# A change to a kernel

A Trainium2 kernel in Tile for eight cores. Each change is traced through the code before it is run; then its result is given, and at the end why.

## The inputs

From the reference program:

~~~python
kernel_name = 'mk_sandwich_d1_jaxref_r4_1d79c3'
_drawn_inputs = setup_float32
def setup_float32(seed: int=0):
    np.random.seed(seed)
    _w = jnp.asarray
    def _L0_attn_setup():
        import jax, jax.numpy as jnp
        import numpy as np
        B, S, D = (4, 512, 256)
        DK, DV = (256, 256)
        key = jax.random.key(0)
        ks = jax.random.split(key, 5)
        x = jax.random.normal(ks[0], (B, S, D), dtype=jnp.float32)
        scale = 1.0 / np.sqrt(D)
        Wq = jax.random.normal(ks[1], (D, DK), dtype=jnp.float32) * scale
        Wk = jax.random.normal(ks[2], (D, DK), dtype=jnp.float32) * scale
        Wv = jax.random.normal(ks[3], (D, DV), dtype=jnp.float32) * scale
        Wo = jax.random.normal(ks[4], (DV, DV), dtype=jnp.float32) * (1.0 / np.sqrt(DV))
        return {'x': x, 'Wq': Wq, 'Wk': Wk, 'Wv': Wv, 'Wo': Wo}
    _L0_attn_in = _L0_attn_setup()
    def _L0_ffn_setup():
        import jax, jax.numpy as jnp
        import numpy as np
        NUM_OPS, B, T, D = (8, 8, 128, 256)
        key = jax.random.key(0)
        k1, k2, k3, k4 = jax.random.split(key, 4)
        x = jax.random.normal(k1, (B, T, D), dtype=jnp.float32)
        W = jax.random.normal(k2, (NUM_OPS, D, D), dtype=jnp.float32) * 0.02
        b = jnp.zeros((NUM_OPS, D), dtype=jnp.float32)
        logits = 0.001 * jax.random.normal(k3, (NUM_OPS,), dtype=jnp.float32)
        u = jax.random.uniform(k4, (NUM_OPS,), dtype=jnp.float32, minval=1e-06, maxval=1.0 - 1e-06)
        return {'x': x, 'W': W, 'b': b, 'logits': logits, 'u': u}
    _L0_ffn_in = _L0_ffn_setup()
    _d = {'L0_attn_x': _L0_attn_in['x'], 'L0_attn_Wq': _L0_attn_in['Wq'], 'L0_attn_Wk': _L0_attn_in['Wk'], 'L0_attn_Wv': _L0_attn_in['Wv'], 'L0_attn_Wo': _L0_attn_in['Wo'], 'L0_ffn_W': _L0_ffn_in['W'], 'L0_ffn_b': _L0_ffn_in['b'], 'L0_ffn_logits': _L0_ffn_in['logits'], 'L0_ffn_u': _L0_ffn_in['u']}
    _x0 = _d['L0_attn_x']
    _d['L0_attn_x'] = jax.random.normal(jax.random.fold_in(jax.random.key(0), 1), (8, 1024, 256), dtype=_x0.dtype)
    del _x0
    return _d
def setup_float32(seed=0):
    import zlib
    import numpy as np
    out = dict(_drawn_inputs(seed))
    spreads = {'L0_ffn_b': (0.0, 0.1)}
    factors = {}
    for name, (base, spread) in spreads.items():
        noise = np.random.default_rng([zlib.crc32(name.encode()), seed]).standard_normal(out[name].shape)
        drawn = base * np.exp(spread * noise) if base else spread * noise
        out[name] = jnp.asarray(drawn.astype(out[name].dtype))
    for name, factor in factors.items():
        out[name] = (out[name] * factor).astype(out[name].dtype)
    return out
def setup_inputs():
    return {k: jnp.asarray(v).astype(jnp.bfloat16) for k, v in setup_float32(0).items()}
~~~

## The kernel

This version passes the check below.

~~~python
import ml_dtypes
import numpy as np
import concourse.bass as bass
from concourse import mybir
from concourse.libnrt import CoreAddress, get_dma_mask_from_physical, logical_to_physical_core_id
ALL = ("core_a", "core_b", "hbm")
F32 = mybir.dt.float32
BF = mybir.dt.bfloat16
AF = mybir.ActivationFunctionType
OP = mybir.AluOpType
AX = mybir.AxisListType
ENG = mybir.EngineType
EPS = 1e-5
NB = 8
BANKS = {'S': 3, 't': 2, 'u': 3}
VAR = 'COOOOOBB'
PLAN = """
bn_s 0; bn_s 1; w_tr 1 Wk; bn_a 0; bn_a 1; w_tr 0 Wq; w_cp 1 v; ln_l 0; bn_s 3; w_cp 0 s; bn_s 2; ln_e 0
c_sum wo 1 v; m_mm; h 1 p; bn_a 2; bn_a 3; c_sum wo 0 v; ln_l 1; h 0 v; ln_e 1; c_mean wo; w_tr 2 Wv
c_sub wo 0 v; h 3 p; m_cp s; h_tr 0; h 2 v; w_cp 2 v; pick 0; h_cp 0 s; b_mm 0; c_sub wo 1 v; pick 1; bn_s 5
h_tr 1; pick 2; b_sq; g_mm 0; pick 3; h_cp 1 v; vo_mm; pick 4; bn_s 4; g_cp 0 s; b_tot; pick 5; g_mm 1; bn_a 5
vo_cp s; b_th; fetch; bn_a 4; bn_s 6; s_mm 0 0 0; ln_l 2; g_cp 1 v; v_mm 0; ln_e 2; s_exp 0 0; h 4 v
s_mm 1 2 1; h 5 v; v_cp 0 s; bn_a 6; v_mm 1; bn_s 7; s_exp 1 2; bn_a 7; pv 0; h_tr 2; v_cp 1 s; mu2
s_mm 1 0 0; h_cp 2 v; mask 1; sq 0 s; c_sum wf 1 v; pv 1; s_exp 1 0; c_sum wf 0 v; r 0 p; g_mm 2; c_sum b 0 v
c_mean wf; ln_l 3; c_mean b; c_sub wf 0 p; c_sub wf 1 v; pv 2; sq 1 s; c_sub b 0 v; x1 0; ln_e 3; v_mm 2
sq 2 s; h 7 v; r 1 s; pv 3; h 6 v; r 2 p; g_cp 2 v; v_cp 2 s; wf_mm; sq 3 s; x1 2; h_tr 3; wf_cp s; x1_tr 0
r 3 p; x1 1; s_mm 2 2 0; var1 2 s; h_cp 3 v; s_mm 2 4 1; x1_cp 0 v; s_exp 2 2; var1 1 v; x1_tr 2; x1_sq 0 p
z 0; r1l 2; s_mm 2 0 0; x1_cp 2 v; s_exp 2 4; x1 3; r1 2; cv 0; r1l 1; z 2; mask 2; vm 0; s_exp 2 0; var1 3 v
x1_tr 3; g_mm 3; r1c 0; y 2; r1l 3; pv 4; r1 0; x1_cp 3 v; g_cp 3 s; sqy 2 v; x1_tr 1; y 0; r1 3; v_mm 3
r2 2 p; sq 4 s; x1_cp 1 s; sqy 0 v; z 3; r 4 p; v_cp 3 s; pv 5; oa 2; y 3; ob 2; r2 0 s; r1 1; sqy 3 v
s_mm 3 2 0; sq 5 s; send 2 0; oa 0; x1 4; r2 3 s; s_mm 3 0 0; ob 0; s_exp 3 2; oa 3; z 1; var1 4 v; r 5 p
s_exp 3 0; x1_tr 4; s_mm 3 6 1; x1_cp 4 v; send 0 1; r1l 4; x1 5; s_mm 3 4 0; s_exp 3 6; ob 3; y 1; x1_tr 5
r1 4; s_exp 3 4; z 4; mask 3; x1_cp 5 v; y 4; z 5; sqy 1 s; send 3 2; pv 7; var1 5 s; sqy 4 v; r2 1 p; r1l 5
r2 4 p; o 1; r1 5; pv 6; sq 7 s; y 5; send 1 3; oa 4; r 7 s; sqy 5 v; ob 4; sq 6 s; x1 7; r2 5 s; send 4 4
var1 7 v; dm 2; x1_tr 7; r 6 s; x1_cp 7 s; oa 5; x1 6; r1l 7; ob 5; dm 2; zn 7; sdc 7; ok 0; var1 6 s; rw 7
x1_tr 6; ok 1; sd 7 v; send 5 5; ok 2; x1_cp 6 v; zb 7; r1l 6; ok 3; sqz 7; zn 6; ok 4; ok 5; sdc 6; r2 7 s
rw 6; sd 6 s; on 7; dm 1; zb 6; sqz 6; send 7 6; r2 6 s; on 6; send 6 7
"""
R_MIN, R_MAX, LR_MIN = 1e-18, 1e18, 1e-6
SAFE = 87.0
SHIFT = 1.0 / 256
V_EXP = 37
SPLIT = 2
SEMS = ((0, 0), (1, 1), (2, 2), (3, 3), (4, 4), (5, 5), (6, 7), (8, 9))
S_OK, S_LOCAL, N_SEMS = 10, 11, 12
V_SCALE = 2.0 ** -V_EXP
def _eps_columns():
    total = 256 * EPS
    a = np.float32(np.sqrt(total) * 0.98).astype(ml_dtypes.bfloat16)
    b = np.float32(np.sqrt(total - float(a) ** 2)).astype(ml_dtypes.bfloat16)
    return float(a), float(b)
EC = _eps_columns()
def input_shard_spec():
    return {"L0_attn_x": (ALL, None, None)}
def kernel(tc, ins, outs):
    nc = tc.nc
    x, out = ins["L0_attn_x"], outs[0]
    with (
        tc.sbuf_pool(name="const", bufs=1) as cp,
        tc.psum_pool(name="ps_s", bufs=BANKS["S"]) as ps_s,
        tc.psum_pool(name="ps_t", bufs=BANKS["t"]) as ps_t,
        tc.psum_pool(name="ps_u", bufs=BANKS["u"]) as ps_u,
    ):
        def sb(shape, dtype, name):
            return cp.tile(shape, dtype, name=name)
        xv = x[0].rearrange("(i p) d -> p i d", p=128)
        x_sb = sb([128, NB, 258], BF, "x_sb")
        nc.vector.memset(x_sb[:, :, 256:257], 0.0)
        wsb = {n: sb([128, 2, 256], BF, n) for n in ("Wq", "Wk", "Wv", "Wo")}
        wv = {n: ins["L0_attn_" + n].rearrange("(c p) e -> p c e", p=128) for n in wsb}
        lu = sb([1, 2, 8], BF, "lu")
        order = [int(step.split()[1]) for step in PLAN.replace("\n", ";").split(";") if step.strip().startswith("send")]
        every = [None] * NB
        for pos, i in enumerate(order):
            m = 8 if SEMS[pos][0] == SEMS[pos][1] else 4
            every[i] = [sb([128, m, 256], BF, f"every{i}_{q}") for q in range(8 // m)]
        nc.scalar.preload_act_table_set("natural_log_exp_and_others")
        for n in ("x0", "Wk", "Wq", "x1", "Wo", "Wv", "x3", "x2"):
            if n[0] == "x":
                g = int(n[1])
                nc.sync.dma_start(out=x_sb[:, 2 * g:2 * g + 2, 0:256], in_=xv[:, 2 * g:2 * g + 2, :])
            else:
                nc.sync.dma_start(out=wsb[n][:], in_=wv[n])
        nc.sync.dma_start(out=lu[:, 0, :], in_=ins["L0_ffn_u"][None, :])
        nc.sync.dma_start(out=lu[:, 1, :], in_=ins["L0_ffn_logits"][None, :])
        warm = sb([128, 512], BF, "warm")
        nc.vector.memset(warm[:], 0.0)
        ident = sb([128, 128], BF, "ident")
        nc.gpsimd.memset(ident[:], 0.0)
        nc.gpsimd.affine_select(out=ident[:], in_=ident[:], compare_op=OP.not_equal, fill=1.0,
                                base=0, pattern=[[-1, 128]], channel_multiplier=1)
        neg = sb([128, 128], BF, "neg")
        nc.gpsimd.memset(neg[:], 0.0)
        nc.gpsimd.affine_select(out=neg[:], in_=neg[:], compare_op=OP.is_ge, fill=-1e30,
                                base=0, pattern=[[1, 128]], channel_multiplier=-1)
        cdiag = sb([128, 128], BF, "cdiag")
        coff = sb([128, 128], BF, "coff")
        nc.gpsimd.memset(cdiag[:], -1.0 / 256)
        nc.gpsimd.affine_select(out=cdiag[:], in_=cdiag[:], compare_op=OP.not_equal, fill=255.0 / 256,
                                base=0, pattern=[[-1, 128]], channel_multiplier=1)
        nc.gpsimd.memset(coff[:], -1.0 / 256)
        eps_t = sb([128, 1], F32, "eps_t")
        nc.vector.memset(eps_t[:], EPS)
        mh = sb([128, 1], F32, "mh")
        nc.vector.memset(mh[:], -0.5)
        v_sb = sb([128, NB, 258], BF, "v_sb")
        nc.vector.memset(v_sb[:, :, 256:257], EC[0] * V_SCALE)
        nc.vector.memset(v_sb[:, :, 257:258], EC[1] * V_SCALE)
        y_sb = sb([128, NB, 258], BF, "y_sb")
        nc.vector.memset(y_sb[:, :, 256:257], EC[0])
        nc.vector.memset(y_sb[:, :, 257:258], EC[1])
        wps = ps_s.tile([128, 512], F32, name="S")
        for _ in range(5):
            nc.tensor.matmul(wps[:], warm[:, 0:128], warm[:], start=True, stop=True)
        def dm(n):
            if "dm" not in T:
                T["dm"] = ps_s.tile([128, 512], F32, name="S")
            for _ in range(n):
                nc.tensor.matmul(T["dm"][:], warm[:, 0:128], warm[:], start=True, stop=True)
        def evac(eng, dst, src, scale=None):
            if eng == "v":
                if scale is None:
                    nc.vector.tensor_copy(out=dst, in_=src)
                else:
                    nc.vector.tensor_scalar(out=dst, in0=src, scalar1=scale, scalar2=None, op0=OP.mult)
            elif scale is None:
                nc.scalar.copy(out=dst, in_=src)
            else:
                nc.scalar.activation(out=dst, in_=src, func=AF.Copy, scale=scale)
        back = sb([128, 1], F32, "back")
        nc.vector.memset(back[:], float(V_EXP * np.log(2)))
        def rsqrt(eng, dst, src, key, v_exp=0):
            if eng == "p":
                nc.gpsimd.tensor_tensor(out=dst, in0=src, in1=mh[:], op=OP.pow)
            else:
                lv = sb([128, src.shape[1]], F32, "lv" + key)
                nc.scalar.activation(out=lv[:], in_=src, func=AF.Ln, scale=4.0 ** v_exp)
                nc.scalar.activation(out=dst, in_=lv[:], func=AF.Exp, scale=-0.5, bias=back[:] if v_exp else 0.0)
        wT = sb([128, 3, 2, 256], BF, "wT")
        m_sb = sb([128, 2, 256], BF, "m_sb")
        woc = sb([128, 2, 256], BF, "woc")
        wvo = sb([128, 2, 256], BF, "wvo")
        hT = sb([128, 2, 1024], BF, "hT")
        gT = sb([128, 2, 1024], BF, "gT")
        mv = sb([128, NB, 2], F32, "mv")
        r0 = sb([128, NB], F32, "r0")
        wf_raw = sb([128, 2, 256], BF, "wf_raw")
        b_raw = sb([128, 1, 256], BF, "b_raw")
        wfc = sb([128, 2, 256], BF, "wfc")
        wf = sb([128, 2, 258], BF, "wf")
        nc.vector.memset(wf[:, :, 256:258], 0.0)
        bcb = sb([128, 1, 258], BF, "bcb")
        nc.vector.memset(bcb[:, :, 256:257], EC[0])
        nc.vector.memset(bcb[:, :, 257:258], EC[1])
        pT = [sb([128, 2 * g + 2, 256], BF, f"pT{g}") for g in range(4)]
        x1s = sb([128, NB, 258], BF, "x1s")
        col = {n: sb([128, NB], F32, "c_" + n) for n in ("ssq", "r", "sq1", "r1", "sq2", "r2")}
        T = {}
        C = {"wo": (woc, wsb["Wo"][:]), "wf": (wfc, wf_raw[:]), "b": (bcb, b_raw[:])}
        def at(n, i):
            return col[n][:, i:i + 1]
        def w_tr(j, n):
            T["w", j] = pt = ps_t.tile([128, 2, 256], BF, name="t")
            for kc in range(2):
                for dc in range(2):
                    nc.tensor.transpose(pt[:, kc, dc * 128:(dc + 1) * 128],
                                        wsb[n][:, dc, kc * 128:(kc + 1) * 128], ident[:])
        def w_cp(j, e):
            evac(e, wT[:, j], T["w", j][:])
        def w_cph(j, q, e):
            evac(e, wT[:, j, q, :], T["w", j][:, q, :])
        def m_mm():
            T["m"] = pm = ps_s.tile([128, 2, 256], F32, name="S")
            for dc in range(2):
                for kc in range(2):
                    nc.tensor.matmul(pm[:, dc, :], wT[:, 0, kc, dc * 128:(dc + 1) * 128], wT[:, 1, kc, :],
                                     start=kc == 0, stop=kc == 1)
        def m_cph(q, e):
            evac(e, m_sb[:, q, :], T["m"][:, q, :], 1.0 / 16)
        def m_cp(e):
            evac(e, m_sb[:], T["m"][:], 1.0 / 16)
        bsum = sb([128, 1], F32, "bsum")
        theta = sb([128, 1], F32, "theta")
        ones = sb([128, 128], BF, "ones")
        nc.vector.memset(ones[:], 1.0)
        ones_f = sb([128, 128], F32, "ones_f")
        nc.vector.memset(ones_f[:], 1.0)
        shift = sb([128, 128], BF, "shift")
        nc.gpsimd.memset(shift[:], 0.0)
        nc.gpsimd.affine_select(out=shift[:], in_=shift[:], compare_op=OP.not_equal, fill=-SHIFT,
                                base=0, pattern=[[-1, 128]], channel_multiplier=1)
        def b_mm(_):
            T["b"] = pm = ps_s.tile([128, 2, 256], F32, name="S")
            for dc in range(2):
                for kc in range(2):
                    nc.tensor.matmul(pm[:, dc, :], m_sb[:, kc, dc * 128:(dc + 1) * 128], m_sb[:, kc, :],
                                     start=kc == 0, stop=False)
                nc.tensor.matmul(pm[:, dc, dc * 128:(dc + 1) * 128], ident[:], shift[:], start=False, stop=True)
        def b_sq():
            jk = sb([128, 512], BF, "jb")
            nc.scalar.activation(out=jk[:], in_=T["b"][:].rearrange("p c e -> p (c e)"), func=AF.Square,
                                 accum_out=bsum[:])
        def b_tot():
            T["bt"] = t = ps_t.tile([128, 1], F32, name="t")
            nc.tensor.matmul(t[:], ones_f[:], bsum[:], start=True, stop=True)
        def b_th():
            nc.vector.tensor_scalar(out=theta[:], in0=T["bt"][:], scalar1=((SAFE / 256) ** 2 - SHIFT) ** 2, scalar2=None, op0=OP.is_le)
        cs = {n: sb([128, 2], F32, "cs" + n) for n in C}
        cm = {n: sb([128, 2], F32, "cm" + n) for n in C}
        def c_sum(key, c, e):
            jk = sb([128, 256], BF, f"jc{key}{c}")
            eng = nc.vector if e == "v" else nc.gpsimd
            eng.tensor_scalar(out=jk[:], in0=C[key][1][:, c, :], scalar1=1.0, scalar2=None, op0=OP.mult,
                              op1=OP.add, accum_out=cs[key][:, c:c + 1])
        def c_mean(key, e="v"):
            n = C[key][1].shape[1]
            eng = nc.vector if e == "v" else nc.gpsimd
            eng.tensor_scalar(out=cm[key][:, 0:n], in0=cs[key][:, 0:n], scalar1=1.0 / 256, scalar2=None, op0=OP.mult)
        def c_sub(key, c, e):
            eng = nc.vector if e == "v" else nc.gpsimd
            eng.tensor_scalar(out=C[key][0][:, c, 0:256], in0=C[key][1][:, c, :], scalar1=cm[key][:, c:c + 1],
                              scalar2=None, op0=OP.subtract)
        def vo_mm():
            T["vo"] = pm = ps_s.tile([128, 2, 256], F32, name="S")
            for dc in range(2):
                for kc in range(2):
                    nc.tensor.matmul(pm[:, dc, :], wT[:, 2, kc, dc * 128:(dc + 1) * 128], woc[:, kc, :],
                                     start=kc == 0, stop=kc == 1)
        def vo_cp(e):
            evac(e, wvo[:], T["vo"][:])
        def bn_s(i):
            T["st", i] = st = sb([128, 6], F32, f"st{i}")
            nc.vector.bn_stats(out=st[:], in_=x_sb[:, i, 0:256])
        def bn_a(i):
            nc.vector.bn_aggr(out=mv[:, i, :], in_=T["st", i][:])
        def ln_l(g):
            T["lv", g] = lv = sb([128, 2, 1], F32, f"lv{g}")
            nc.scalar.activation(out=lv[:], in_=mv[:, 2 * g:2 * g + 2, 1:2], func=AF.Ln, bias=eps_t[:], scale=1.0)
        def ln_e(g):
            nc.scalar.activation(out=r0[:, 2 * g:2 * g + 2, None], in_=T["lv", g][:], func=AF.Exp, scale=-0.5)
        def h(i, e):
            T["h", i] = t = sb([128, 256], BF, f"h{i}")
            eng = nc.vector if e == "v" else nc.gpsimd
            eng.tensor_scalar(out=t[:], in0=x_sb[:, i, 0:256], scalar1=mv[:, i, 0:1], scalar2=r0[:, i:i + 1],
                              op0=OP.subtract, op1=OP.mult)
        def h_tr(g):
            T["hT", g] = tp = ps_t.tile([128, 2, 256], BF, name="t")
            for j in range(2):
                for dc in range(2):
                    nc.tensor.transpose(tp[:, dc, j * 128:(j + 1) * 128],
                                        T["h", 2 * g + j][:, dc * 128:(dc + 1) * 128], ident[:])
        def h_cp(g, e):
            evac(e, hT[:, :, g * 256:(g + 1) * 256], T["hT", g][:])
        def g_mm(g):
            T["G", g] = pg = ps_s.tile([128, 2, 256], F32, name="S")
            for ec in range(2):
                for dc in range(2):
                    nc.tensor.matmul(pg[:, ec, :], m_sb[:, dc, ec * 128:(ec + 1) * 128],
                                     hT[:, dc, g * 256:(g + 1) * 256], start=dc == 0, stop=dc == 1)
        def g_cp(g, e):
            evac(e, gT[:, :, g * 256:(g + 1) * 256], T["G", g][:], theta[:] if g else None)
        def v_mm(g):
            T["V", g] = pv = ps_s.tile([128, 2, 256], F32, name="S")
            for j in range(2):
                i = 2 * g + j
                for dc in range(2):
                    nc.tensor.matmul(pv[:, j, :], hT[:, dc, i * 128:(i + 1) * 128], wvo[:, dc, :],
                                     start=dc == 0, stop=dc == 1)
        def v_cp(g, e):
            evac(e, v_sb[:, 2 * g:2 * g + 2, 0:256], T["V", g][:], V_SCALE)
        def s_mm(g, j, later):
            T["S", g, j] = S = ps_s.tile([128, 2, 256], F32, name="S")
            diag = j == 2 * g
            for a in range(2):
                lo = 128 * a if diag else 0
                for dc in range(2):
                    nc.tensor.matmul(S[:, a, lo:256], hT[:, dc, (j + a) * 128:(j + a + 1) * 128],
                                     gT[:, dc, g * 256 + lo:(g + 1) * 256], start=dc == 0, stop=dc == 1 and (bool(later) or not diag))
                if diag and not later:
                    nc.tensor.matmul(S[:, a, lo:lo + 128], ident[:], neg[:], start=False, stop=True)
        def s_exp(g, j):
            S, t = T["S", g, j], pT[g]
            sc = 1.0 if g else theta[:]
            if j == 2 * g:
                nc.scalar.activation(out=t[:, j, :], in_=S[:, 0, :], func=AF.Exp, scale=sc)
                nc.scalar.activation(out=t[:, j + 1, 128:256], in_=S[:, 1, 128:256], func=AF.Exp, scale=sc)
            else:
                nc.scalar.activation(out=t[:, j:j + 2, :], in_=S[:], func=AF.Exp, scale=sc)
        def mask(g):
            for a in range(2):
                d = pT[g][:, 2 * g + a, a * 128:(a + 1) * 128]
                nc.gpsimd.affine_select(out=d, in_=d, compare_op=OP.is_ge, fill=0.0, base=0,
                                        pattern=[[1, 128]], channel_multiplier=-1)
        musq = sb([128, NB, 1], F32, "musq")
        ebias = sb([128, NB, 1], F32, "ebias")
        def mu2():
            nc.gpsimd.tensor_tensor(out=musq[:], in0=mv[:, :, 0:1], in1=mv[:, :, 0:1], op=OP.mult)
            nc.gpsimd.tensor_scalar(out=ebias[:], in0=musq[:], scalar1=-1.0, scalar2=EPS, op0=OP.mult, op1=OP.add)
        def x1_sq(i, e):
            T["qT", i] = t = sb([128, 2, 128], BF, f"qT{i}")
            eng = nc.vector if e == "v" else nc.gpsimd
            eng.tensor_tensor(out=t[:], in0=T["xT", i][:], in1=T["xT", i][:], op=OP.mult)
        def cv(i):
            T["cv", i] = t = ps_t.tile([128, 1], F32, name="t")
            for dc in range(2):
                nc.tensor.matmul(t[:], T["qT", i][:, dc, :], ones[:, 0:1], start=dc == 0, stop=dc == 1)
        def vm(i):
            nc.vector.scalar_tensor_tensor(out=at("sq1", i), in0=T["cv", i][:], scalar=1.0 / 256, in1=musq[:, i, :],
                                           op0=OP.mult, op1=OP.max)
        def r1c(i):
            T["lb", i] = lv = sb([128, 1], F32, f"lb{i}")
            nc.scalar.activation(out=lv[:], in_=at("sq1", i), func=AF.Ln, bias=ebias[:, i, :], scale=1.0)
        gi = sb([1, 8], mybir.dt.uint32, "gi")
        pk = [sb([1, 8], F32, f"g{q}") for q in range(5)]
        def pick(q):
            g1, g2, g3, g4, g5 = (t[:] for t in pk)
            if q == 0:
                nc.scalar.activation(out=g1, in_=lu[:, 0, :], func=AF.Ln)
            elif q == 1:
                nc.vector.tensor_scalar(out=g2, in0=g1, scalar1=-1.0, scalar2=1e-19, op0=OP.mult, op1=OP.max)
            elif q == 2:
                nc.scalar.activation(out=g3, in_=g2, func=AF.Ln)
            elif q == 3:
                nc.vector.tensor_tensor(out=g4, in0=lu[:, 1, :], in1=g3, op=OP.subtract)
            elif q == 4:
                nc.vector.max(out=g5, in_=g4)
            else:
                nc.vector.max_index(out=gi[:], in_max=g5, in_values=g4)
        def fetch():
            idx = nc.sync.value_load(gi[0:1, 0:1], min_val=0, max_val=7)
            nc.sync.dma_start(out=wf_raw[:],
                              in_=ins["L0_ffn_W"][bass.ds(idx, 1), :, :].rearrange("o (c p) e -> p (o c) e", p=128))
            nc.sync.dma_start(out=b_raw[:, 0, :], in_=ins["L0_ffn_b"][bass.ds(idx, 1), :].broadcast_to([128, 256]))
        def wf_mm():
            T["wf"] = pw = ps_s.tile([128, 2, 256], F32, name="S")
            for dc in range(2):
                for kc in range(2):
                    nc.tensor.matmul(pw[:, dc, :], cdiag[:] if dc == kc else coff[:], wfc[:, kc, :],
                                     start=kc == 0, stop=kc == 1)
        def wf_cp(e):
            evac(e, wf[:, :, 0:256], T["wf"][:])
        def pv(i):
            g, a = divmod(i, 2)
            T["u", i] = u = ps_u.tile([128, 258], F32, name="u")
            for t in range(i + 1):
                nc.tensor.matmul(u[:], pT[g][:, t, a * 128:(a + 1) * 128], v_sb[:, t, :], start=t == 0, stop=t == i)
        def sq(i, e):
            jk = sb([128, 258], BF, f"jk{i}")
            nc.scalar.activation(out=jk[:], in_=T["u", i][:], func=AF.Square, scale=1.0 / 16, accum_out=at("ssq", i))
        def r(i, e):
            rsqrt(e, at("r", i), at("ssq", i), f"a{i}", V_EXP)
        def x1(i):
            nc.vector.scalar_tensor_tensor(out=x1s[:, i, 0:257], in0=T["u", i][:, 0:257], scalar=at("r", i),
                                           in1=x_sb[:, i, 0:257], op0=OP.mult, op1=OP.add)
        def x1_tr(i):
            T["x", i] = tp = ps_t.tile([128, 2, 128], BF, name="t")
            for dc in range(2):
                nc.tensor.transpose(tp[:, dc, :], x1s[:, i, dc * 128:(dc + 1) * 128], ident[:])
        def x1_cp(i, e):
            T["xT", i] = t = sb([128, 2, 128], BF, f"x1T{i}")
            evac(e, t[:], T["x", i][:])
        def var1(i, e):
            T["v1", i] = e
            if e == "v":
                st = sb([128, 6], F32, f"st1{i}")
                nc.vector.bn_stats(out=st[:], in_=x1s[:, i, 0:256])
                T["mv1", i] = m = sb([128, 2], F32, f"mv1{i}")
                nc.vector.bn_aggr(out=m[:], in_=st[:])
            else:
                jk = sb([128, 256], BF, f"jl{i}")
                nc.scalar.activation(out=jk[:], in_=x1s[:, i, 0:256], func=AF.Square, bias=mv[:, i, 0:1], scale=-1.0,
                                     accum_out=at("sq1", i))
        def r1l(i):
            T["lb", i] = lv = sb([128, 1], F32, f"lb{i}")
            if T["v1", i] == "v":
                nc.scalar.activation(out=lv[:], in_=T["mv1", i][:, 1:2], func=AF.Ln, bias=eps_t[:], scale=1.0)
            else:
                nc.scalar.activation(out=lv[:], in_=at("sq1", i), func=AF.Ln, bias=eps_t[:], scale=1.0 / 256)
        def r1(i):
            nc.scalar.activation(out=at("r1", i), in_=T["lb", i][:], func=AF.Exp, scale=-0.5)
        def r1p(i):
            if T["v1", i] == "v":
                src = T["mv1", i][:, 1:2]
            else:
                src = at("sq1", i)
                nc.gpsimd.tensor_scalar(out=src, in0=src, scalar1=1.0 / 256, scalar2=None, op0=OP.mult)
            if VAR[i] == "B":
                T["sdc", i] = t = sb([128, 1], BF, f"sdc{i}")
                nc.gpsimd.tensor_scalar(out=t[:], in0=src, scalar1=EPS, scalar2=0.5, op0=OP.add, op1=OP.pow)
            else:
                nc.gpsimd.tensor_scalar(out=at("r1", i), in0=src, scalar1=EPS, scalar2=-0.5, op0=OP.add, op1=OP.pow)
        def z(i):
            T["z", i] = t = ps_u.tile([128, 256], F32, name="u")
            for dc in range(2):
                nc.tensor.matmul(t[:], T["xT", i][:, dc, :], wf[:, dc, 0:256], start=dc == 0, stop=dc == 1)
        def y(i):
            nc.vector.scalar_tensor_tensor(out=y_sb[:, i, 0:256], in0=T["z", i][:], scalar=at("r1", i),
                                           in1=bcb[:, 0, 0:256], op0=OP.mult, op1=OP.add)
        def sdc(i):
            T["sdc", i] = t = sb([128, 1], BF, f"sdc{i}")
            nc.scalar.activation(out=t[:], in_=T["lb", i][:], func=AF.Exp, scale=0.5)
        def rw(i):
            T["rw", i] = t = ps_t.tile([1, 128], F32, name="t")
            nc.tensor.matmul(t[:], T["sdc", i][:], ident[:], start=True, stop=True)
        def sd(i, e):
            T["sd", i] = t = sb([1, 128], BF, f"sd{i}")
            evac(e, t[:], T["rw", i][:])
        def zn(i):
            T["z", i] = t = ps_u.tile([128, 258], F32, name="u")
            for dc in range(2):
                nc.tensor.matmul(t[:], T["xT", i][:, dc, :], wf[:, dc, :], start=dc == 0, stop=False)
        def zb(i):
            nc.tensor.matmul(T["z", i][:], T["sd", i][:], bcb[0:1, 0, :], start=False, stop=True)
        def sqz(i):
            jk = sb([128, 258], BF, f"jm{i}")
            nc.scalar.activation(out=jk[:], in_=T["z", i][:], func=AF.Square, scale=1.0 / 16, accum_out=at("sq2", i))
        def on(i):
            nc.vector.scalar_tensor_tensor(out=every[i][0][:, 0, :], in0=T["z", i][:, 0:256], scalar=at("r2", i),
                                           in1=x1s[:, i, 0:256], op0=OP.mult, op1=OP.add)
        def sqy(i, e):
            jk = sb([128, 258], BF, f"jm{i}")
            if e == "v":
                nc.vector.tensor_tensor_reduce(out=jk[:], in0=y_sb[:, i, :], in1=y_sb[:, i, :], op0=OP.mult, op1=OP.add,
                                               scale=1.0 / 256, scalar=0.0, accum_out=at("sq2", i))
                return
            nc.scalar.activation(out=jk[:], in_=y_sb[:, i, :], func=AF.Square, scale=1.0 / 16, accum_out=at("sq2", i))
        def r2(i, e):
            rsqrt(e, at("r2", i), at("sq2", i), f"c{i}")
        def oa(i):
            T["oa", i] = t = sb([128, 256], BF, f"oa{i}")
            nc.vector.tensor_scalar(out=t[:], in0=y_sb[:, i, 0:256], scalar1=at("r2", i), scalar2=None, op0=OP.mult)
        def ob(i):
            nc.gpsimd.tensor_tensor(out=every[i][0][:, 0, :], in0=T["oa", i][:], in1=x1s[:, i, 0:256], op=OP.add)
        def o(i):
            nc.vector.scalar_tensor_tensor(out=every[i][0][:, 0, :], in0=y_sb[:, i, 0:256], scalar=at("r2", i),
                                           in1=x1s[:, i, 0:256], op0=OP.mult, op1=OP.add)
        def send(i, pos):
            cc = T["cc"]
            sems = SEMS[pos]
            m = 8 // len(every[i])
            for arm in tc.SwitchCoreId([ENG.Pool, ENG.SP], n=128):
                rank = arm.logical % 8
                me = logical_to_physical_core_id(arm.logical, 0)
                if rank:
                    to = logical_to_physical_core_id(arm.logical - rank, 0)
                    peer = CoreAddress.from_physical(to)
                    cc.remote_dma(every[i][rank // m][:, rank % m, :], every[i][0][:, 0, :],
                                  remote_sem=cc.sems[sems[rank // 4]], pid=peer.pnc, routing_id=peer.rid,
                                  dma_engine_mask=get_dma_mask_from_physical(me, to), local_sem=cc.sems[S_LOCAL])
                    if pos == NB - 1:
                        cc.wait_inc(cc.sems[S_LOCAL], NB * get_dma_mask_from_physical(me, to).bit_count(),
                                    acquire_for_writing=[e[0][:, 0, :] for e in every], block_collective=True)
                    continue
                inc = [get_dma_mask_from_physical(logical_to_physical_core_id(arm.logical + q, 0), me).bit_count()
                       for q in range(8)]
                cc.wait_entry_barrier(synchronizes=[e[:] for e in every[i]])
                if pos < NB - 1 and SEMS[pos + 1] == sems:
                    continue
                done = [q for q in range(pos + 1) if SEMS[q] == sems]
                for q, e in enumerate(every[i]):
                    cc.wait_inc(cc.sems[sems[q]], len(done) * sum(inc[max(q * m, 1):(q + 1) * m]),
                                acquire=[every[order[p]][q][:] for p in done])
                    for p in done:
                        rows = slice(order[p] * 128, (order[p] + 1) * 128)
                        for c, d in [(0, 4), (4, 8)] if p < SPLIT else [(0, m)]:
                            nc.sync.dma_start(
                                out=out[q * m + c:q * m + d, rows, :].rearrange("r p f -> p r f"),
                                in_=every[order[p]][q][:, c:d, :])
        okt = [sb([128, NB, 1], F32, f"ok{q}") for q in range(3)]
        okc = sb([128, 1], F32, "okc")
        okb = sb([128, 1], BF, "okb")
        ok_mine = sb([128, 2], F32, "ok_mine")
        nc.vector.memset(ok_mine[:], 0.0)
        ok_all = sb([128, 8, 2], F32, "ok_all")
        def ok(q):
            if q == 0:
                nc.vector.tensor_scalar(out=okt[0][:], in0=col["r"][:, :, None], scalar1=R_MIN, scalar2=theta[:],
                                        op0=OP.is_ge, op1=OP.mult)
            elif q == 1:
                nc.vector.scalar_tensor_tensor(out=okt[1][:], in0=col["r"][:, :, None], scalar=R_MAX, in1=okt[0][:],
                                               op0=OP.is_le, op1=OP.mult)
            elif q == 2:
                nc.vector.scalar_tensor_tensor(out=okt[2][:], in0=x1s[:, :, 256:257], scalar=LR_MIN, in1=okt[1][:],
                                               op0=OP.is_ge, op1=OP.mult, accum_out=okc[:])
                nc.vector.tensor_copy(out=okb[:], in_=okc[:])
            elif q == 3:
                T["ok"] = t = ps_t.tile([128, 1], F32, name="t")
                nc.tensor.matmul(t[:], ones[:], okb[:], start=True, stop=True)
            elif q == 4:
                nc.vector.tensor_scalar(out=ok_mine[:, 0:1], in0=T["ok"][:], scalar1=float(128 * NB), scalar2=None,
                                        op0=OP.is_ge)
            else:
                inc = T["cc"].remote_dma_broadcast_einops(ok_all[:], ok_mine[:], remote_sem=T["cc"].sems[S_OK],
                                                          repeat="R p f -> S p R f")
                T["ok_inc"] = inc
        fns = {n: f for n, f in locals().items() if callable(f)}
        with tc.collective(replica_groups=[list(range(8))], shared_outs=[h_[:] for e in every for h_ in e] + [ok_all[:]],
                           sems=N_SEMS) as cc:
            T["cc"] = cc
            with tc.manual_schedule(engines={ENG.PE, ENG.Activation, ENG.DVE, ENG.Pool}):
                for step in PLAN.replace("\n", ";").split(";"):
                    if step.strip():
                        name, *args = step.split()
                        fns[name](*[int(q) if q.isdigit() else q for q in args])
                cc.wait_inc(cc.sems[S_OK], T["ok_inc"], acquire=[ok_all[:]])
        bad = sb([1, 1], F32, "bad")
        nc.vector.tensor_reduce(out=bad[:], in_=ok_all[0:1, :, 0:1].rearrange("p r f -> p (r f)"), axis=AX.X, op=OP.min)
        badi = sb([1, 1], mybir.dt.uint32, "badi")
        nc.vector.tensor_copy(out=badi[:], in_=bad[:])
        good = nc.values_load(badi[0:1, 0:1])
        with tc.If(good == 0):
            slow_path(tc, ins, out, cp, (ps_s, ps_t, ps_u),
                      dict(ident=ident, hT=hT, m_sb=m_sb, v_sb=v_sb, x_sb=x_sb, wf=wf, bcb=bcb, mv=mv, eps_t=eps_t, back=back))
def slow_path(tc, ins, out, cp, pools, c):
    nc = tc.nc
    ps_s, ps_t, ps_u = pools
    ident, hT, v_sb, x_sb = c["ident"], c["hT"], c["v_sb"], c["x_sb"]
    with tc.sbuf_pool(name="slow", bufs=1) as sp:
        neg = sp.tile([128, 128], BF, name="sneg")
        nc.gpsimd.memset(neg[:], 0.0)
        nc.gpsimd.affine_select(out=neg[:], in_=neg[:], compare_op=OP.is_ge, fill=-1e30,
                                base=0, pattern=[[-1, 128]], channel_multiplier=1)
        res = sp.tile([128, NB, 256], BF, name="sres")
        y = sp.tile([128, 258], BF, name="sy")
        nc.vector.memset(y[:, 256:257], EC[0])
        nc.vector.memset(y[:, 257:258], EC[1])
        P = sp.tile([128, 1024], BF, name="sP")
        PT = sp.tile([128, NB, 128], BF, name="sPT")
        jk = sp.tile([128, 258], BF, name="sjk")
        x1 = sp.tile([128, 256], BF, name="sx1")
        x1T = sp.tile([128, 2, 128], BF, name="sx1T")
        col = sp.tile([128, 16], F32, name="scol")
        def rsqrt(q, bias=0.0, scale=1.0, back=0.0):
            nc.scalar.activation(out=col[:, q:q + 1], in_=col[:, q:q + 1], func=AF.Ln, bias=bias, scale=scale)
            nc.scalar.activation(out=col[:, q:q + 1], in_=col[:, q:q + 1], func=AF.Exp, scale=-0.5, bias=back)
        gT = sp.tile([128, 2, 1024], BF, name="sgT")
        for g in range(4):
            pg = ps_s.tile([128, 2, 256], F32, name="S")
            for ec in range(2):
                for dc in range(2):
                    nc.tensor.matmul(pg[:, ec, :], c["m_sb"][:, dc, ec * 128:(ec + 1) * 128],
                                     hT[:, dc, g * 256:(g + 1) * 256], start=dc == 0, stop=dc == 1)
            nc.vector.tensor_copy(out=gT[:, :, g * 256:(g + 1) * 256], in_=pg[:])
        for i in range(NB):
            L = 128 * (i + 1)
            parts = []
            for c0 in range(0, L, 512):
                w = min(512, L - c0)
                last = c0 + w == L
                S = ps_s.tile([128, 512], F32, name="S")
                for dc in range(2):
                    nc.tensor.matmul(S[:, 0:w], gT[:, dc, i * 128:(i + 1) * 128], hT[:, dc, c0:c0 + w],
                                     start=dc == 0, stop=dc == 1 and not last)
                if last:
                    nc.tensor.matmul(S[:, w - 128:w], ident[:], neg[:], start=False, stop=True)
                parts.append((S, c0, w))
            for q, (S, c0, w) in enumerate(parts):
                nc.vector.tensor_reduce(out=col[:, q:q + 1], in_=S[:, 0:w], axis=AX.X, op=OP.max, negate=True)
            if len(parts) > 1:
                nc.vector.tensor_tensor(out=col[:, 0:1], in0=col[:, 0:1], in1=col[:, 1:2], op=OP.min)
            for S, c0, w in parts:
                nc.scalar.activation(out=P[:, c0:c0 + w], in_=S[:, 0:w], func=AF.Exp, bias=col[:, 0:1], scale=1.0)
            for t in range(i + 1):
                tp = ps_t.tile([128, 128], BF, name="t")
                nc.tensor.transpose(tp[:], P[:, t * 128:(t + 1) * 128], ident[:])
                nc.vector.tensor_copy(out=PT[:, t, :], in_=tp[:])
            u = ps_u.tile([128, 258], F32, name="u")
            for t in range(i + 1):
                nc.tensor.matmul(u[:], PT[:, t, :], v_sb[:, t, :], start=t == 0, stop=t == i)
            nc.scalar.activation(out=jk[:], in_=u[:], func=AF.Square, scale=1.0 / 16, accum_out=col[:, 2:3])
            rsqrt(2, scale=4.0 ** V_EXP, back=c["back"][:])
            nc.vector.scalar_tensor_tensor(out=x1[:], in0=u[:, 0:256], scalar=col[:, 2:3], in1=x_sb[:, i, 0:256],
                                           op0=OP.mult, op1=OP.add)
            nc.scalar.activation(out=jk[:, 0:256], in_=x1[:], func=AF.Square, bias=c["mv"][:, i, 0:1], scale=-1.0,
                                 accum_out=col[:, 3:4])
            rsqrt(3, bias=c["eps_t"][:], scale=1.0 / 256)
            z = ps_u.tile([128, 256], F32, name="u")
            for dc in range(2):
                tp = ps_t.tile([128, 128], BF, name="t")
                nc.tensor.transpose(tp[:], x1[:, dc * 128:(dc + 1) * 128], ident[:])
                nc.vector.tensor_copy(out=x1T[:, dc, :], in_=tp[:])
            for dc in range(2):
                nc.tensor.matmul(z[:], x1T[:, dc, :], c["wf"][:, dc, 0:256], start=dc == 0, stop=dc == 1)
            nc.vector.scalar_tensor_tensor(out=y[:, 0:256], in0=z[:], scalar=col[:, 3:4], in1=c["bcb"][:, 0, 0:256],
                                           op0=OP.mult, op1=OP.add)
            nc.scalar.activation(out=jk[:], in_=y[:], func=AF.Square, scale=1.0 / 16, accum_out=col[:, 4:5])
            rsqrt(4)
            nc.vector.scalar_tensor_tensor(out=res[:, i, :], in0=y[:, 0:256], scalar=col[:, 4:5], in1=x1[:],
                                           op0=OP.mult, op1=OP.add)
        every = sp.tile([128, 8, NB, 256], BF, name="severy")
        with tc.collective(replica_groups=[list(range(8))], shared_outs=[every[:]], sems=1) as cc:
            inc = cc.remote_dma_broadcast_einops(every[:].rearrange("p r i d -> p r (i d)"),
                                                 res[:].rearrange("p i d -> p (i d)"), remote_sem=cc.sems[0],
                                                 repeat="R p f -> S p R f")
            cc.wait_inc(cc.sems[0], inc, acquire=[every[:]])
        for r in range(8):
            nc.sync.dma_start(out=out[r].rearrange("(i p) d -> p i d", p=128), in_=every[:, r])
~~~

## The check

Each version is built for the chip and then run in the instruction-level simulator with its race detector on. The run must end, and the outputs must be finite and agree with the reference within bounds. A version can fail by a data race, a semaphore race, a deadlock, NaN or inf, wrong values, a read of memory that it has not written, or a refusal by the build. The simulator fills memory that was never written with NaN and refuses most reads of bytes that still belong to an earlier tile. Tile gives a tile its slot at its first write; tiles of one tag take their slots in the order in which the code first writes them, while other ready work may be reordered; a deadlock over slots is found when the kernel is built. The race detector takes semaphore waits and drains, with what follows from them, as order. Queue order serves between TensorE's matmuls and transposes, except in the row-tile case below; on another engine it does not order a compute instruction's write after an earlier compute instruction's read, whatever the distance. It also counts as data races, when nothing orders them, two engines on one PSUM bank and 32-partition quadrant, reads included; two matmuls from different row tiles of one tiling mode into one bank and quadrant; and two Pool instructions in which different Q7 cores both read or both write the same 16 partitions, the cores being counted from each operand's start partition. A wait on an engine's compute instruction covers its earlier compute instructions. Most reads of SBUF or PSUM bytes last written under another tensor's name are refused, padding included.

## Change 1, to the kernel above

~~~diff
--- before.py
+++ after.py
@@ -13,28 +13,28 @@
 EPS = 1e-5
 NB = 8
 BANKS = {'S': 3, 't': 2, 'u': 3}
-VAR = 'COOOOOBB'
+VAR = 'OOOOCOBB'
 PLAN = """
-bn_s 0; bn_s 1; w_tr 1 Wk; bn_a 0; bn_a 1; w_tr 0 Wq; w_cp 1 v; ln_l 0; bn_s 3; w_cp 0 s; bn_s 2; ln_e 0
-c_sum wo 1 v; m_mm; h 1 p; bn_a 2; bn_a 3; c_sum wo 0 v; ln_l 1; h 0 v; ln_e 1; c_mean wo; w_tr 2 Wv
-c_sub wo 0 v; h 3 p; m_cp s; h_tr 0; h 2 v; w_cp 2 v; pick 0; h_cp 0 s; b_mm 0; c_sub wo 1 v; pick 1; bn_s 5
-h_tr 1; pick 2; b_sq; g_mm 0; pick 3; h_cp 1 v; vo_mm; pick 4; bn_s 4; g_cp 0 s; b_tot; pick 5; g_mm 1; bn_a 5
-vo_cp s; b_th; fetch; bn_a 4; bn_s 6; s_mm 0 0 0; ln_l 2; g_cp 1 v; v_mm 0; ln_e 2; s_exp 0 0; h 4 v
-s_mm 1 2 1; h 5 v; v_cp 0 s; bn_a 6; v_mm 1; bn_s 7; s_exp 1 2; bn_a 7; pv 0; h_tr 2; v_cp 1 s; mu2
-s_mm 1 0 0; h_cp 2 v; mask 1; sq 0 s; c_sum wf 1 v; pv 1; s_exp 1 0; c_sum wf 0 v; r 0 p; g_mm 2; c_sum b 0 v
-c_mean wf; ln_l 3; c_mean b; c_sub wf 0 p; c_sub wf 1 v; pv 2; sq 1 s; c_sub b 0 v; x1 0; ln_e 3; v_mm 2
-sq 2 s; h 7 v; r 1 s; pv 3; h 6 v; r 2 p; g_cp 2 v; v_cp 2 s; wf_mm; sq 3 s; x1 2; h_tr 3; wf_cp s; x1_tr 0
-r 3 p; x1 1; s_mm 2 2 0; var1 2 s; h_cp 3 v; s_mm 2 4 1; x1_cp 0 v; s_exp 2 2; var1 1 v; x1_tr 2; x1_sq 0 p
-z 0; r1l 2; s_mm 2 0 0; x1_cp 2 v; s_exp 2 4; x1 3; r1 2; cv 0; r1l 1; z 2; mask 2; vm 0; s_exp 2 0; var1 3 v
-x1_tr 3; g_mm 3; r1c 0; y 2; r1l 3; pv 4; r1 0; x1_cp 3 v; g_cp 3 s; sqy 2 v; x1_tr 1; y 0; r1 3; v_mm 3
-r2 2 p; sq 4 s; x1_cp 1 s; sqy 0 v; z 3; r 4 p; v_cp 3 s; pv 5; oa 2; y 3; ob 2; r2 0 s; r1 1; sqy 3 v
-s_mm 3 2 0; sq 5 s; send 2 0; oa 0; x1 4; r2 3 s; s_mm 3 0 0; ob 0; s_exp 3 2; oa 3; z 1; var1 4 v; r 5 p
-s_exp 3 0; x1_tr 4; s_mm 3 6 1; x1_cp 4 v; send 0 1; r1l 4; x1 5; s_mm 3 4 0; s_exp 3 6; ob 3; y 1; x1_tr 5
-r1 4; s_exp 3 4; z 4; mask 3; x1_cp 5 v; y 4; z 5; sqy 1 s; send 3 2; pv 7; var1 5 s; sqy 4 v; r2 1 p; r1l 5
-r2 4 p; o 1; r1 5; pv 6; sq 7 s; y 5; send 1 3; oa 4; r 7 s; sqy 5 v; ob 4; sq 6 s; x1 7; r2 5 s; send 4 4
-var1 7 v; dm 2; x1_tr 7; r 6 s; x1_cp 7 s; oa 5; x1 6; r1l 7; ob 5; dm 2; zn 7; sdc 7; ok 0; var1 6 s; rw 7
-x1_tr 6; ok 1; sd 7 v; send 5 5; ok 2; x1_cp 6 v; zb 7; r1l 6; ok 3; sqz 7; zn 6; ok 4; ok 5; sdc 6; r2 7 s
-rw 6; sd 6 s; on 7; dm 1; zb 6; sqz 6; send 7 6; r2 6 s; on 6; send 6 7
+bn_s 1; bn_s 0; w_tr 1 Wk; bn_a 1; bn_a 0; w_tr 0 Wq; w_cp 1 v; ln_l 0; bn_s 3; w_cp 0 s; bn_s 2; ln_e 0
+bn_a 3; dm 512 0; m_mm; c_sum wo 0 v; h 1 p; bn_a 2; c_sum wo 1 v; ln_l 1; h 0 v; ln_e 1; c_mean wo; bn_s 5
+w_tr 2 Wv; h 3 p; m_cp s; h_tr 0; c_sub wo 0 v; h 2 v; w_cp 2 s; b_mm 0; c_sub wo 1 v; h_cp 0 v; pick 0
+h_tr 1; pick 1; bn_a 5; b_sq; bn_s 7; g_mm 0; h_cp 1 v; vo_mm; pick 2; g_cp 0 s; bn_a 7; pick 3; bn_s 4; b_tot
+g_mm 1; vo_cp s; pick 4; b_th; bn_a 4; s_mm 0 0 0; pick 5; g_cp 1 v; ln_l 2; fetch; v_mm 1; ln_e 2; s_exp 0 0
+h 5 v; s_mm 1 2 1; h 4 v; v_cp 1 s; bn_s 6; v_mm 0; s_exp 1 2; bn_a 6; s_mm 1 0 0; mu2; v_cp 0 v; ln_l 3
+mask 1; ln_e 3; h_tr 2; s_exp 1 0; h 7 v; pv 0; h_cp 2 v; pv 1; sq 0 s; pv 3; c_sum wf 1 v; sq 1 s
+c_sum wf 0 v; r 0 p; h 6 v; g_mm 2; sq 3 s; c_mean wf; c_sum b 0 v; r 1 p; c_sub wf 1 v; v_mm 2; c_sub wf 0 v
+g_cp 2 s; r 3 p; x1 0; wf_mm; v_cp 2 s; c_mean b; x1 1; c_sub b 0 p; pv 2; x1 3; wf_cp s; s_mm 2 4 1; var1 0 v
+sq 2 s; x1_tr 3; x1_tr 0; s_exp 2 4; var1 3 v; s_mm 2 0 0; r 2 p; x1_cp 3 s; x1_cp 0 v; s_mm 2 2 0; r1p 0
+r1l 3; x1 2; s_exp 2 0; mask 2; z 3; var1 1 v; r1 3; h_tr 3; s_exp 2 2; y 3; x1_tr 2; z 0; x1_cp 2 s; h_cp 3 v
+pv 5; var1 2 s; sqy 3 v; r1l 1; y 0; g_mm 3; r2 3 p; r1l 2; sq 5 s; sqy 0 v; x1_tr 1; r1 2; g_cp 3 s; z 2
+r 5 p; oa 3; pv 4; y 2; ob 3; r2 0 s; x1 5; x1_cp 1 s; s_mm 3 2 0; sq 4 s; sqy 2 v; send 3 0; s_mm 3 4 0; r1 1
+oa 0; s_exp 3 2; r 4 p; var1 5 v; z 1; r2 2 s; ob 0; x1_tr 5; x1 4; s_mm 3 6 1; s_exp 3 4; oa 2; s_mm 3 0 0
+send 0 1; y 1; s_exp 3 6; ob 2; x1_cp 5 v; x1_tr 4; r1l 5; v_mm 3; sqy 1 v; s_exp 3 0; mask 3; x1_cp 4 v; z 5
+r1 5; v_cp 3 s; x1_sq 4 v; z 4; send 2 2; y 5; cv 4; r2 1 s; pv 7; vm 4; sqy 5 v; r1c 4; o 1; r1 4; r2 5 p
+y 4; pv 6; send 1 3; sq 7 s; oa 5; sqy 4 v; ob 5; r 7 s; sq 6 s; x1 7; send 5 4; r2 4 s; r 6 p; dm 1232 1
+x1_tr 7; var1 7 s; oa 4; x1_cp 7 v; ob 4; x1 6; r1l 7; dm 880 1; zn 7; sdc 7; ok 0; var1 6 s; send 4 5; rw 7
+x1_tr 6; ok 1; sd 7 v; ok 2; x1_cp 6 v; r1l 6; dm 416 1; zb 7; ok 3; sqz 7; zn 6; ok 4; ok 5; sdc 6; r2 7 s
+dm 368 1; rw 6; sd 6 s; on 7; dm 640 1; zb 6; sqz 6; send 7 6; r2 6 s; on 6; send 6 7
 """
 R_MIN, R_MAX, LR_MIN = 1e-18, 1e18, 1e-6
 SAFE = 87.0
@@ -112,11 +112,12 @@
         wps = ps_s.tile([128, 512], F32, name="S")
         for _ in range(5):
             nc.tensor.matmul(wps[:], warm[:, 0:128], warm[:], start=True, stop=True)
-        def dm(n):
-            if "dm" not in T:
+        def dm(n, late):
+            if late and "dm" not in T:
                 T["dm"] = ps_s.tile([128, 512], F32, name="S")
-            for _ in range(n):
-                nc.tensor.matmul(T["dm"][:], warm[:, 0:128], warm[:], start=True, stop=True)
+            for c in range(0, n, 512):
+                w = min(512, n - c)
+                nc.tensor.matmul((T["dm"] if late else wps)[:, 0:w], warm[:, 0:128], warm[:, 0:w], start=True, stop=True)
         def evac(eng, dst, src, scale=None):
             if eng == "v":
                 if scale is None:
~~~

### Trace

1. The hunks in order.
 - `VAR` goes from 'COOOOOBB' to 'OOOOCOBB'. It is read only in `r1p`.
 - `PLAN` is rewritten: new step order, new engines, send order 3,0,2,1,5,4,7,6, tile 0's variance through `var1 0 v; r1p 0`, and tile 4's through `x1_sq 4 v; cv 4; vm 4; r1c 4`. It touches tags S (3 slots), t (2), u (3) and the send semaphores by position.
 - `dm(n, late)`: n now counts columns; with late=0 it writes `wps`, with late=1 a tile of tag S.

2. `dm`. `T` is assigned after the def, but before the first call, so the closure finds it. `dm 512 0` gives c=0, w=512. `dm 1232 1` gives w=512, 512, 208; `dm 880 1` gives 512, 368. Every width is at most 512 fp32, one bank. Each call's moving slice is `warm[:, 0:w]`, and `warm` is memset whole. `wps` already holds a slot from the five warm-up matmuls. Does the added write meet a slot already given away? It is traced before `m_mm`, and a tile is released after all its accessors, so it stays inside wps's life. Nothing reads these tiles; only TensorE writes them.

3. Tag S, walked in plan order with live tiles.
 - m (freed by `m_cp s`), b (`b_sq`), G0, vo with G0 (`g_cp 0`), G1 with vo (`vo_cp`), S00 with G1 (`g_cp 1`), V1 with S00 (`s_exp 0 0`).
 - S12 with V1, V0 with S12, S10 with V0, all emptied by `s_exp 1 0`.
 - G2, V2, then wf after `g_cp 2`; `wf_cp s` precedes `s_mm 2 4 1`. Then S24; S20 and S22; G3; S32 and S34; S36 after `s_exp 3 2`; S30 after `s_exp 3 4`; V3 after `s_exp 3 6`; last, dm after `v_cp 3`.
 The maximum is two live; dm keeps one to the end, when no other S tile follows. Plan order itself therefore satisfies every slot wait, and the per-engine orders are cuts of it.

4. Tag t, two slots. w1 and w0 are both copied before w2. w2 and hT0 are live together; `w_cp 2 s` and `h_cp 0 v` precede `h_tr 1`. bt ends at `b_th`, before hT2. x3 and x0 are both copied before `h_tr 3`; hT3 and x2 both go before `x1_tr 1`. `x1_cp 5 v; x1_tr 4` never overlap. `cv 4` comes after `x1_cp 4 v` and ends at `vm 4`. rw7 and x6 share the two slots; `sd 7 v` and `x1_cp 6 v` precede `ok 3`, and `ok 4` precedes `rw 6`. Never three.

5. Tag u, three slots. u0, u1 and u3 fill all three. Can `pv 2` then block for ever? `x1 0` and `x1 1` come before it, with `r 0 p`, `r 1 p`, `sq 0` and `sq 1` ahead of them, so two slots open. Later: z0 and u5; `y 0`; z2; u4 (three live: u5, z2, u4); `y 2` and `x1 5` before z1. z5 and z4, `y 5`, u7, `y 4`, u6; `x1 7` and `x1 6` before `zn 7` and `zn 6`. No cycle.

6. The early half's producers. `bn_a` runs 1,0 before `ln_l 0`; 3,2 before `ln_l 1`; 5,4 before `ln_l 2`; 7,6 before `ln_l 3`. Each `h` follows its `ln_e`, and each `h_tr` its two `h`. `mu2` reads all eight means; the last, `bn_a 6`, stands before it. `b_th` precedes `g_cp 1 v` and `s_exp 0 0`, the first uses of `theta`. `c_sub wo` 0 and 1 and `w_cp 2 s` precede `vo_mm`; `vo_cp s` precedes `v_mm 1`. `pick 0` to `pick 5` keep their order, and `fetch` follows `pick 5`.

7. Attention. `pv 3` is now ahead of `pv 2`: it reads pT1 blocks 0..3 and v 0..3, from `s_exp 1 2`, `s_exp 1 0`, `mask 1`, `v_cp 1 s`, `v_cp 0 v`, all earlier. The diagonals with later=1 are (1,2), (2,4), (3,6); `mask 1`, `mask 2`, `mask 3` each follow the diagonal's `s_exp` and precede that group's `pv`. `pv 7` follows `v_cp 3 s` and `mask 3`. The unwritten left half of each odd diagonal block is read by no pv: for even i the loop stops at t=i.

8. `c_sub b 0 p` is new on Pool. Its input `b_raw` and scalar `cm["b"]` are SBUF; its output is `bcb[:, 0, 0:256]`. `c_sum b 0 v` and `c_mean b` precede it, and the first reader, `y 3`, comes later. Pool never sees PSUM: no `p` step takes a PSUM operand.

9. `r1p 0` was never executed before. T["v1",0] is "v", so src is `T["mv1", 0][:, 1:2]`, written by `var1 0 v`. VAR[0] is 'O', so the else branch writes `at("r1", 0)` = (var+EPS)^-0.5, fp32 in SBUF. It uses an add then a pow with immediates; Pool already runs pow through `rsqrt`'s "p" arm and a two-op tensor_scalar in `mu2`. Had VAR[0] stayed 'C' the same branch would run. `y 0` reads it later, under the same tensor.

10. Tile 4. `x1_cp 4 v` writes xT; `x1_sq 4 v` squares it on DVE with both inputs from partition 0, so the Trainium skill's VectorE hazard of inputs starting in different quadrants cannot arise. `cv 4` sums 256 squares; `vm 4` writes sq1 = max(sum/256, mu²); `r1c 4` adds ebias = EPS−mu² from `mu2`. That gives Var+EPS, since `woc`'s centring keeps the row mean. T["lb",4] is set by `r1c`; `r1l 4` is not called, so the missing T["v1",4] is never looked up. `r1 4` precedes `y 4`.

11. Other tiles. Each remaining tile has `var1` before `r1l`, then `r1` before `y` or `sdc` before `rw`. `sqy`, `r2`, then `oa`/`ob` or `o` precede each of the first six sends: ob 3, ob 0, ob 2, o 1, ob 5, ob 4. `r 1 p` and `r 3 p` compute the inverse root without the 4^37 factors, which cancel in the "s" arm (e^(−½·37·ln4)·2^37 = 1): same value.

12. Sends. `order` is parsed from PLAN, so it becomes [3,0,2,1,5,4,7,6]; the pos arguments 0..7 match it. Positions 6 and 7 still hold tiles 7 and 6, so `every[7]` and `every[6]` keep m=4 and the two-semaphore pairs; the rest have m=8. Rows come from `order[p]*128`. The counts per semaphore are those of the old code, one tile each. Sources are protected until the last wait on `S_LOCAL`.

13. Tail. `r 6 p` precedes `ok 0`; `x1 6` precedes `ok 2`. `zn 7`, `rw 7`, `sd 7 v`, `zb 7`, `sqz 7` are in order; the dm groups between them sit in another bank, so their clearing of written-bits cannot touch z's open sum (the clear covers one 2 KiB bank, as the Trainium skill states).

14. Weighing: no place stayed open. The riskiest new access is `r1p 0`, a Pool write of `at("r1", 0)` feeding `y 0`; it closes with `var1 0 v` ahead of it and Tile's tracking of the c_r1 column. The forecast is a pass.

Verdict before the run: it passes the check (chance of passing: 88 in 100).

### Result

The version was refused by the build.

~~~text
AssertionError: tensor_scalar on nc.gpsimd: op0=add and op1=pow must each be one of bypass, add, subtract, mult, max, min, is_equal, is_gt, is_ge, is_le, is_lt, the Pool engine's TENSOR_SCALAR op set (neuron-cc: NCC_IXCG966 "Instruction engine check failed (Pool)"; a bit-vector op pair is a Vector-engine-only form there, NCC_IBIR766). not_equal and the bit-vector ops run on nc.vector.tensor_scalar; divide, pow, mod and abs_max on neither engine's tensor_scalar
~~~

## Trying a fix

The message refuses a Pool `tensor_scalar` with `op0=add` and `op1=pow`: pow is outside the listed set on either engine's `tensor_scalar`. The new step `r1p 0` is the first call of `r1p`. `VAR[0]` is 'O', so its else branch issues `scalar1=EPS, scalar2=-0.5, op0=OP.add, op1=OP.pow`. Step 9 took two precedents as cover, but `mu2` uses only mult and add, and the "p" arm of `rsqrt` runs pow through `tensor_tensor` with `mh`. A repair can add EPS with an allowed `tensor_scalar`, then raise the sum to -0.5 through that `tensor_tensor`, keeping tile 0's root on Pool as planned. The 'B' branch has the same slip with exponent 0.5; multiplying the sum by its inverse root gives that square root without another constant.

~~~diff
--- before.py
+++ after.py
@@ -386,9 +386,10 @@
                 src = at("sq1", i)
                 nc.gpsimd.tensor_scalar(out=src, in0=src, scalar1=1.0 / 256, scalar2=None, op0=OP.mult)
+            ve = sb([128, 1], F32, f"ve{i}")
+            nc.gpsimd.tensor_scalar(out=ve[:], in0=src, scalar1=EPS, scalar2=None, op0=OP.add)
+            nc.gpsimd.tensor_tensor(out=at("r1", i), in0=ve[:], in1=mh[:], op=OP.pow)
             if VAR[i] == "B":
                 T["sdc", i] = t = sb([128, 1], BF, f"sdc{i}")
-                nc.gpsimd.tensor_scalar(out=t[:], in0=src, scalar1=EPS, scalar2=0.5, op0=OP.add, op1=OP.pow)
-            else:
-                nc.gpsimd.tensor_scalar(out=at("r1", i), in0=src, scalar1=EPS, scalar2=-0.5, op0=OP.add, op1=OP.pow)
+                nc.gpsimd.tensor_tensor(out=t[:], in0=ve[:], in1=at("r1", i), op=OP.mult)
         def z(i):
             T["z", i] = t = ps_u.tile([128, 256], F32, name="u")
~~~

The sum uses a single add, and pow runs in the `tensor_tensor` form already used by `r 0 p`, so the refused pair is gone. All operands are [128, 1] fp32 in SBUF from partition 0. `ve0` adds one small tile, and Tile orders its write before the pow and the pow before `y 0`. The refusal came while the code was being traced, so a later fault could still be hidden; the slot walk and the sends show none. A pass is likely. Chance of passing: 86 in 100.

The patched version passed the check.

The run confirms that the build accepts the split and that the outputs stay within bounds; the patched version was not run on a chip. The patch cures the fault for the check and keeps the whole plan, at the price of one more Pool instruction and the tile `ve0`. `r1p 0` is the one call, so no run reached the 'B' branch, with its square root by `OP.mult`, or the scaling by 1/256; both stay unproven. "All operands are [128, 1] fp32" holds for `r1p 0`; in the 'B' branch the product goes to the bf16 tile `sdc`.

## Why change 1 failed

The rule comes from the message: an operation is legal for an engine in a given instruction form, so pow in Pool's `tensor_tensor` does not make it legal in Pool's `tensor_scalar`. What protected these lines before was that the earlier plan never called `r1p`. They lay dead in the passing kernel and emitted no instruction, so that pass said nothing about them.

On a chip. The build refuses this version, so no program exists and nothing reaches a chip.

The trace in hindsight. Step 9 found the right instruction and cleared it wrongly, by joining two different forms: one precedent is `tensor_tensor`, the other has no pow. The step had itself noted that `r1p 0` "was never executed before", and no printed live line uses pow in `tensor_scalar` on any engine. Every live `OP.pow` goes through `tensor_tensor` with the `mh` column, a detour that hinted at the limit. Step 14 then named this as the riskiest access but closed it on ordering, not on whether the instruction form is legal.

Step 3 also says of the last `dm` tile that "no other S tile follows", which is false: `slow_path` writes S tiles after the plan. It does no harm, since the `dm` tile has had its last use by then, and it has no bearing on the message. The refusal tests none of the steps on order, slots or semaphores. The patched version keeps the plan and passes, so its run does test them for the check.

To carry over. When a changed schedule first calls a helper that was dead code, check each op of its instructions against that engine and that instruction form; pow passing in Pool's `tensor_tensor` says nothing of Pool's `tensor_scalar`.
